# A change to a kernel

A Trainium2 kernel in Tile for eight cores. Each change is traced through the code before it is run; then its result is given, and at the end why.

## The inputs

From the reference program:

~~~python
kernel_name = 'mk_xattn_ffn_d2_seqx_r8_54e696'
~~~

The reference program's inputs, by name, type and shape, before any split over the cores:

~~~text
x: bfloat16 [32, 128, 128]
ctx_1024: bfloat16 [32, 128, 128]
L0_xattn_w_q: bfloat16 [128, 128]
L0_xattn_b_q: bfloat16 [128]
L0_xattn_w_k: bfloat16 [128, 128]
L0_xattn_b_k: bfloat16 [128]
L0_xattn_w_v: bfloat16 [128, 128]
L0_xattn_b_v: bfloat16 [128]
L0_xattn_w_o: bfloat16 [128, 128]
L0_xattn_b_o: bfloat16 [128]
L0_ffn_gate_w: bfloat16 [8, 128]
L0_ffn_expert_w: bfloat16 [8, 128, 128]
L1_xattn_Wq: bfloat16 [128, 128]
L1_xattn_bq: bfloat16 [128]
L1_xattn_Wk: bfloat16 [128, 128]
L1_xattn_bk: bfloat16 [128]
L1_xattn_Wv: bfloat16 [128, 128]
L1_xattn_bv: bfloat16 [128]
L1_xattn_Wo: bfloat16 [128, 128]
L1_xattn_bo: bfloat16 [128]
L1_ffn_router_w: bfloat16 [128, 8]
L1_ffn_gate_proj: bfloat16 [8, 128, 352]
L1_ffn_up_proj: bfloat16 [8, 128, 352]
L1_ffn_down_proj: bfloat16 [8, 352, 128]
~~~

## The kernel

This version passes the check below.

~~~python
import heapq
import numpy as np
import concourse.bass as bass
import concourse.tile as tile
from concourse import mybir
BF = mybir.dt.bfloat16
FH = mybir.dt.float16
F32 = mybir.dt.float32
U32 = mybir.dt.uint32
ACTF = mybir.ActivationFunctionType
ALU = mybir.AluOpType
PSUM = bass.MemoryType.PSUM
NB = 4
P = 128
H = 16
DH = 8
E = 8
F = 352
SCALE = float(1.0 / np.sqrt(8.0))
def input_shard_spec():
    ax = ("core_a", "core_b", "hbm")
    return {"x": (ax, None, None), "ctx_1024": (ax, None, None)}
def kernel(tc, ins, outs):
    nc = tc.nc
    out = outs[0]
    x_d, ctx_d = ins["x"], ins["ctx_1024"]
    hm = ((np.arange(P)[:, None] // DH) % 4 == np.arange(4)[None, :]).astype(np.float32)
    cst_d = nc.inline_tensor(np.concatenate([hm, np.tile(np.arange(8, dtype=np.float32), (P, 1))], axis=1), "c_f32")
    with (
        tc.tile_pool(name="const", bufs=1) as cp,
        tc.tile_pool(name="work", bufs=4) as wp,
        tc.tile_pool(name="ps", bufs=8, space=PSUM) as ps,
    ):
        def gen(shape, dt=F32):
            return ps.tile(shape, dt, name="g", tag="g")
        def wk(shape, dt, name, bufs=None):
            if bufs is None:
                return wp.tile(shape, dt, name=name, tag=name)
            return wp.tile(shape, dt, name=name, tag=name, bufs=bufs)
        cx = cp.tile([P, NB, P], BF, name="cx")
        nc.scalar.dma_start(out=cx[:], in_=ctx_d.rearrange("b t d -> t b d"))
        xb = cp.tile([P, NB, P], BF, name="xb")
        nc.sync.dma_start(out=xb[:], in_=x_d.rearrange("b t d -> t b d"))
        w0 = cp.tile([P, 4, P], BF, name="w0")
        names0 = ["L0_xattn_w_q", "L0_xattn_w_k", "L0_xattn_w_v", "L0_xattn_w_o"]
        nc.scalar.dma_start(out=w0[:, 1, :], in_=ins[names0[1]][:, :])
        cst = cp.tile([P, 12], F32, name="cst")
        nc.sync.dma_start(out=cst[:], in_=cst_d[:])
        hmask = cst[:, 0:4]
        iota8 = cst[:, 4:12]
        nc.sync.dma_start(out=w0[:, 0, :], in_=ins[names0[0]][:, :])
        nc.sync.dma_start(out=w0[:, 2, :], in_=ins[names0[2]][:, :])
        nc.sync.dma_start(out=w0[:, 3, :], in_=ins[names0[3]][:, :])
        bo = cp.tile([P, 2, P], BF, name="bo")
        nc.sync.dma_start(out=bo[:, 0, :], in_=ins["L0_xattn_b_o"][:].partition_broadcast(P))
        gw = cp.tile([E, P], BF, name="gw")
        nc.sync.dma_start(out=gw[:], in_=ins["L0_ffn_gate_w"][:, :])
        ew = cp.tile([P, E, P], BF, name="ew")
        nc.sync.dma_start(out=ew[:], in_=ins["L0_ffn_expert_w"].rearrange("e f h -> f e h"))
        w1 = cp.tile([P, 4, P], BF, name="w1")
        for i, n in enumerate(["L1_xattn_Wq", "L1_xattn_Wk", "L1_xattn_Wv", "L1_xattn_Wo"]):
            nc.sync.dma_start(out=w1[:, i, :], in_=ins[n][:, :])
        nc.sync.dma_start(out=bo[:, 1, :], in_=ins["L1_xattn_bo"][:].partition_broadcast(P))
        rw = cp.tile([P, E], BF, name="rw")
        nc.sync.dma_start(out=rw[:], in_=ins["L1_ffn_router_w"][:, :])
        wg = cp.tile([P, E * F + 32], BF, name="wg")
        wu = cp.tile([P, E * F + 32], BF, name="wu")
        nc.sync.dma_start(out=wg[:, :E * F].rearrange("d (e f) -> d e f", e=E),
                          in_=ins["L1_ffn_gate_proj"].rearrange("e d f -> d e f"))
        nc.sync.dma_start(out=wu[:, :E * F].rearrange("d (e f) -> d e f", e=E),
                          in_=ins["L1_ffn_up_proj"].rearrange("e d f -> d e f"))
        wd = cp.tile([P, E, 3, P], BF, name="wd")
        dn = ins["L1_ffn_down_proj"]
        nc.sync.dma_start(out=wd[:, :, 0, :], in_=dn[:, 0:128, :].rearrange("e f d -> f e d"))
        nc.sync.dma_start(out=wd[:, :, 1, :], in_=dn[:, 128:256, :].rearrange("e f d -> f e d"))
        nc.sync.dma_start(out=wd[:96, :, 2, :], in_=dn[:, 256:352, :].rearrange("e f d -> f e d"))
        with tc.manual_schedule(engines={mybir.EngineType.PE, mybir.EngineType.Activation, mybir.EngineType.DVE, mybir.EngineType.Pool}):
            zero = cp.tile([P, 512], BF, name="zero")
            idb = cp.tile([P, P], BF, name="idb")
            idh = cp.tile([P, P], FH, name="idh")
            mhalf = cp.tile([P, NB], F32, name="mhalf")
            pb = cp.tile([P, 4], BF, name="pb")
            pbf = cp.tile([P, 4], F32, name="pbf")
            nc.vector.memset(zero[:], 0.0)
            nc.vector.memset(idb[:], 1.0)
            nc.vector.memset(mhalf[:], -0.5)
            nc.gpsimd.affine_select(out=idb[:], in_=idb[:], pattern=[[-1, P]], compare_op=ALU.is_equal, fill=0.0,
                                    base=0, channel_multiplier=1)
            for i, n in enumerate(["L0_xattn_b_q", "L0_xattn_b_v", "L1_xattn_bq", "L1_xattn_bv"]):
                nc.gpsimd.dma_start(out=pb[:, i:i + 1], in_=ins[n][:].unsqueeze(1))
            nc.vector.tensor_copy(idh[:], idb[:])
            warm = gen([P, 512])
            for _ in range(7):
                nc.tensor.matmul(warm[:], lhsT=zero[:, 0:P], rhs=zero[:], start=True, stop=True)
            cxT = cp.tile([P, NB, P], BF, name="cxT")
            w0T = cp.tile([P, 4, P], BF, name="w0T")
            W = [[w0T[:, i, :] for i in range(4)], [w1[:, i, :] for i in range(4)]]
            xn0 = cp.tile([P, NB, P], FH, name="xn0")
            xnT = cp.tile([P, NB, P], FH, name="xnT")
            mv0 = cp.tile([P, NB, 2], F32, name="mv0")
            rs0 = cp.tile([P, NB], F32, name="rs0")
            KT, V = [None] * 2, [None] * 2
            KT[0] = cp.tile([P, 4, NB * P], FH, name="ktm0")
            KT[1] = cp.tile([P, 4, NB * P], FH, name="ktm1")
            V[0] = cp.tile([P, NB, H, DH + 1], FH, name="v0")
            V[1] = cp.tile([P, NB, H, DH + 1], FH, name="v1")
            def stats0(b):
                st = wk([P, 6], F32, "st")
                nc.vector.bn_stats(out=st[:], in_=xb[:, b, :])
                nc.vector.bn_aggr(out=mv0[:, b, :], in_=st[:])
            def rstd0(b0, b1):
                nc.vector.tensor_scalar(rs0[:, b0:b1], mv0[:, b0:b1, 1], 1e-5, None, ALU.add)
                nc.gpsimd.tensor_tensor(rs0[:, b0:b1], rs0[:, b0:b1], mhalf[:, b0:b1], ALU.pow)
            def norm0(b):
                nc.vector.tensor_scalar(xn0[:, b, :], xb[:, b, :], mv0[:, b, 0:1], rs0[:, b:b + 1], ALU.subtract, ALU.mult)
            def transposed(src_aps, ident, dt):
                tp = gen([P, len(src_aps), P], dt)
                for i, s in enumerate(src_aps):
                    nc.tensor.transpose(tp[:, i, :], s, ident)
                return tp
            stats0(0)
            rstd0(0, 1)
            t_cx = transposed([cx[:, b, :] for b in range(NB)], idb[:], BF)
            nc.scalar.copy(cxT[:], t_cx[:])
            t_wk = transposed([w0[:, 1, :]], idb[:], BF)
            nc.vector.tensor_copy(w0T[:, 1:2, :], t_wk[:])
            t_wq = transposed([w0[:, 0, :]], idb[:], BF)
            nc.vector.tensor_copy(w0T[:, 0:1, :], t_wq[:])
            g_k = gen([P, NB * P])
            nc.tensor.matmul(g_k[:], lhsT=W[0][1], rhs=cxT[:].rearrange("p b t -> p (b t)"), start=True, stop=True)
            norm0(0)
            t_x0 = transposed([xn0[:, 0, :]], idh[:], FH)
            for j in range(2):
                nc.scalar.mul(KT[0][:, j, :], g_k[:], hmask[:, j:j + 1])
            for j in range(2, 4):
                nc.vector.tensor_scalar(KT[0][:, j, :], g_k[:], hmask[:, j:j + 1], None, ALU.mult)
                if j == 2:
                    nc.vector.tensor_copy(xnT[:, 0:1, :], t_x0[:])
            nc.gpsimd.tensor_copy(pbf[:, 0:2], pb[:, 0:2])
            for b in range(1, NB):
                stats0(b)
            rstd0(1, 4)
            t_wv = transposed([w0[:, 2, :]], idb[:], BF)
            nc.scalar.copy(w0T[:, 2:3, :], t_wv[:])
            t_wo = transposed([w0[:, 3, :]], idb[:], BF)
            def setup1():
                yield "P", 0.1
                nc.gpsimd.memset(V[0][:, :, :, DH:DH + 1], 1.0)
                g = gen([P, NB, H, DH])
                for b in range(NB):
                    nc.tensor.matmul(g[:, b, :, :].rearrange("p h d -> p (h d)"), lhsT=cxT[:, b, :], rhs=W[0][2],
                                     start=True, stop=True)
                for b in range(1, NB):
                    norm0(b)
                yield "V", 0.7
                t_x = transposed([xn0[:, b, :] for b in range(1, NB)], idh[:], FH)
                yield "P", 0.3
                nc.vector.tensor_copy(xnT[:, 1:NB, :], t_x[:])
                yield "V", 0.3
                nc.vector.tensor_copy(V[0][:, :, :, 0:DH], g[:])
                yield "V", 0.6
                nc.scalar.copy(w0T[:, 3:4, :], t_wo[:])
                yield "A", 0.2
            ewT = cp.tile([P, E, P], BF, name="ewT")
            gwT = cp.tile([P, E], BF, name="gwT")
            cmask = cp.tile([P, P], BF, name="cmask")
            def setup2():
                yield None, 2.0
                tp = gen([P, E], BF)
                nc.tensor.transpose(tp[:], gw[:], idb[:E, :E])
                nc.vector.tensor_copy(gwT[:], tp[:])
                nc.gpsimd.memset(cmask[:], 0.0)
                nc.gpsimd.affine_select(out=cmask[:], in_=cmask[:], pattern=[[1, P]], compare_op=ALU.is_ge, fill=-30000.0,
                                        base=0, channel_multiplier=-1)
                nc.gpsimd.tensor_copy(pbf[:, 2:4], pb[:, 2:4])
                nc.gpsimd.memset(wg[:, E * F:], 0.0)
                nc.gpsimd.memset(wu[:, E * F:], 0.0)
                yield "G", 1.0
                for k in range(2):
                    tp = gen([P, 4, P], BF)
                    for i in range(4):
                        nc.tensor.transpose(tp[:, i, :], ew[:, 4 * k + i, :], idb[:])
                    yield "P", 0.45
                    nc.vector.tensor_copy(ewT[:, 4 * k:4 * k + 4, :], tp[:])
                    yield "V", 0.33
                kt = cp.tile([P, NB * P], FH, name="kt1")
                g = gen([P, NB * P])
                nc.tensor.matmul(g[:], lhsT=W[1][1], rhs=cxT[:].rearrange("p b t -> p (b t)"), start=True, stop=True)
                yield "P", 0.43
                nc.scalar.copy(kt[:], g[:])
                yield "A", 0.48
                for j in range(4):
                    nc.vector.tensor_scalar(KT[1][:, j, :], kt[:], hmask[:, j:j + 1], None, ALU.mult)
                    yield "V", 0.26
                nc.gpsimd.memset(V[1][:, :, :, DH:DH + 1], 1.0)
                g = gen([P, NB, H, DH])
                for b in range(NB):
                    nc.tensor.matmul(g[:, b, :, :].rearrange("p h d -> p (h d)"), lhsT=cxT[:, b, :], rhs=W[1][2],
                                     start=True, stop=True)
                yield "P", 0.43
                nc.scalar.copy(V[1][:, :, :, 0:DH], g[:])
                yield "A", 0.48
            def layernorm(src, dst):
                st = wk([P, 6], F32, "st")
                nc.vector.bn_stats(out=st[:], in_=src)
                mv = wk([P, 2], F32, "mv")
                yield "V", 0.2
                nc.vector.bn_aggr(out=mv[:], in_=st[:])
                yield "V", 0.08
                rs = wk([P, 1], F32, "rs")
                nc.gpsimd.tensor_scalar(rs[:], mv[:, 1:2], 1e-5, None, ALU.add)
                nc.gpsimd.tensor_tensor(rs[:], rs[:], mhalf[:, 0:1], ALU.pow)
                yield "G", 0.78
                nc.vector.tensor_scalar(dst, src, mv[:, 0:1], rs[:], ALU.subtract, ALU.mult)
                yield "V", 0.3
            def attention(l, b, xT):
                q = gen([P, P])
                nc.tensor.matmul(q[:], lhsT=W[l][0], rhs=xT, start=True, stop=True)
                yield "P", 0.11
                qT = wk([P, P], FH, "qT")
                nc.vector.tensor_scalar(qT[:], q[:], pbf[:, 2 * l:2 * l + 1], None, ALU.add)
                yield "V", 0.26
                pr = wk([P, H, P], BF, "pr")
                for hf in range(2):
                    ss = []
                    for k in range(2):
                        s = gen([P, 4, P])
                        if l == 1:
                            nc.tensor.matmul(s[:], lhsT=idb[:], rhs=cmask[:].unsqueeze(1).broadcast_to([P, 4, P]),
                                             start=True, stop=False, skip_group_check=True)
                        ss.append(s)
                    for j in range(4):
                        for k in range(2):
                            r = slice(64 * hf + 32 * k, 64 * hf + 32 * k + 32)
                            nc.tensor.matmul(ss[k][:, j, :], lhsT=KT[l][r, j, b * P:(b + 1) * P], rhs=qT[r, :],
                                             start=(l == 0), stop=True, skip_group_check=True)
                    yield "P", 0.6 + 0.6 * l
                    for k in range(2):
                        g4 = 2 * hf + k
                        nc.scalar.activation(pr[:, 4 * g4:4 * g4 + 4, :], ss[k][:], ACTF.Exp, scale=SCALE)
                        yield "A", 0.48
                o = gen([P, H, DH + 1])
                for h in range(H):
                    nc.tensor.matmul(o[:, h, :], lhsT=pr[:, h, :], rhs=V[l][:, b, h, :], start=True, stop=True)
                yield "P", 0.43
                rc = wk([P, H], F32, "rc")
                nc.vector.reciprocal(rc[:], o[:, :, DH])
                on = wk([P, H, DH], FH, "on")
                nc.vector.tensor_tensor(on[:], o[:, :, 0:DH], rc[:].unsqueeze(2).broadcast_to([P, H, DH]), ALU.mult)
                yield "V", 0.5
                tp = gen([P, P], FH)
                nc.tensor.transpose(tp[:], on[:].rearrange("p h d -> p (h d)"), idh[:])
                yield "P", 0.11
                oT = wk([P, P], FH, "oT")
                nc.vector.tensor_scalar(oT[:], tp[:], pbf[:, 2 * l + 1:2 * l + 2], None, ALU.add)
                yield "V", 0.2
                y = gen([P, P])
                nc.tensor.matmul(y[:], lhsT=idb[:], rhs=bo[:, l, :], start=True, stop=False)
                if l == 0:
                    nc.tensor.matmul(y[:], lhsT=idb[:], rhs=xb[:, b, :], start=False, stop=False)
                nc.tensor.matmul(y[:], lhsT=oT[:], rhs=W[l][3], start=False, stop=True)
                yield "P", 0.33
                return y
            def transpose1(src, dst):
                tp = gen([P, P], FH)
                nc.tensor.transpose(tp[:], src, idh[:])
                yield "P", 0.11
                nc.scalar.copy(dst, tp[:])
                yield "A", 0.16
            def spread(w8, xn, dst):
                dg = wk([P, E, P], FH, "dg")
                for k in range(2):
                    nc.gpsimd.affine_select(out=dg[:, 4 * k:4 * k + 4, :], in_=w8[:, 4 * k:4 * k + 4].unsqueeze(2).broadcast_to([P, 4, P]),
                                            pattern=[[0, 4], [-1, P]], compare_op=ALU.is_equal, fill=0.0, base=0, channel_multiplier=1)
                yield "G", 1.16
                for k in range(2):
                    g = gen([P, 4, P])
                    nc.tensor.matmul(g[:].rearrange("p e t -> p (e t)"), lhsT=xn,
                                     rhs=dg[:, 4 * k:4 * k + 4, :].rearrange("p e t -> p (e t)"), start=True, stop=True)
                    yield "P", 0.43
                    if k == 0:
                        nc.scalar.copy(dst[:, 4 * k:4 * k + 4, :], g[:])
                        yield "A", 0.48
                    else:
                        nc.vector.tensor_copy(dst[:, 4 * k:4 * k + 4, :], g[:])
                        yield "V", 0.6
            x3 = cp.tile([P, NB, P], F32, name="x3")
            x3nT = cp.tile([P, NB, P], FH, name="x3nT")
            xw = [cp.tile([P, E, 2, P], FH, name="xw%d" % i) for i in range(2)]
            fin = cp.tile([P, NB, P], BF, name="fin")
            state = {"exp": 0, "router": 0}
            def batch(b):
                y = yield from attention(0, b, xnT[:, b, :])
                x1 = wk([P, P], F32, "x1")
                nc.scalar.copy(x1[:], y[:])
                xn = wk([P, P], FH, "xn")
                yield from layernorm(y[:], xn[:])
                xT = wk([P, P], FH, "xT")
                yield from transpose1(xn[:], xT[:])
                gs = gen([P, E])
                nc.tensor.matmul(gs[:], lhsT=xT[:], rhs=gwT[:], start=True, stop=True)
                yield "P", 0.05
                m8 = wk([P, 8], F32, "m8")
                nc.vector.max(out=m8[:], in_=gs[:])
                yield "V", 0.1
                i8 = wk([P, 8], U32, "i8")
                nc.vector.max_index(out=i8[:], in_max=m8[:], in_values=gs[:])
                yield "V", 0.1
                oh = wk([P, E], FH, "oh")
                nc.vector.tensor_tensor(oh[:], iota8, i8[:, 0:1].broadcast_to([P, E]), ALU.is_equal)
                yield "V", 0.1
                xe = wk([P, E, P], FH, "xe")
                yield from spread(oh[:], xn[:], xe)
                y = gen([P, P])
                nc.tensor.matmul(y[:], lhsT=xT[:], rhs=idh[:], start=True, stop=False)
                for e in range(E):
                    nc.tensor.matmul(y[:], lhsT=xe[:, e, :], rhs=ewT[:, e, :], start=False, stop=(e == E - 1))
                yield "P", 0.9
                x2 = wk([P, P], F32, "x2")
                nc.vector.tensor_tensor(x2[:], y[:], x1[:], ALU.add)
                yield "V", 0.2
                xn = wk([P, P], FH, "xn")
                yield from layernorm(x2[:], xn[:])
                xT = wk([P, P], FH, "xT")
                yield from transpose1(xn[:], xT[:])
                y = yield from attention(1, b, xT[:])
                nc.vector.tensor_tensor(x3[:, b, :], y[:], x2[:], ALU.add)
                yield "V", 0.2
                state["exp"] += 1
                xn = wk([P, P], FH, "xn")
                yield from layernorm(x3[:, b, :], xn[:])
                yield from transpose1(xn[:], x3nT[:, b, :])
                rs = gen([P, E])
                nc.tensor.matmul(rs[:], lhsT=x3nT[:, b, :], rhs=rw[:], start=True, stop=True)
                yield "P", 0.05
                m8 = wk([P, 8], F32, "m8")
                nc.vector.max(out=m8[:], in_=rs[:])
                yield "V", 0.1
                df = wk([P, 2], F32, "df")
                nc.vector.tensor_tensor(df[:, 0:1], m8[:, 0:1], m8[:, 1:2], ALU.subtract)
                nc.scalar.activation(df[:, 1:2], df[:, 0:1], ACTF.Tanh, scale=0.5)
                i8 = wk([P, 8], U32, "i8")
                nc.vector.max_index(out=i8[:], in_max=m8[:], in_values=rs[:])
                yield "V", 0.15
                oh2 = wk([P, 2, E], F32, "oh2")
                nc.vector.tensor_tensor(oh2[:], iota8.unsqueeze(1).broadcast_to([P, 2, E]),
                                        i8[:, 0:2].unsqueeze(2).broadcast_to([P, 2, E]), ALU.is_equal)
                hd = wk([P, 2, E], F32, "hd")
                yield "V", 0.1
                nc.vector.tensor_tensor(hd[:, 0, :], oh2[:, 0, :], oh2[:, 1, :], ALU.subtract)
                nc.vector.tensor_tensor(hd[:, 1, :], oh2[:, 0, :], oh2[:, 1, :], ALU.add)
                yield "V", 0.2
                w8f = wk([P, E], F32, "w8f")
                nc.vector.scalar_tensor_tensor(w8f[:], hd[:, 0, :], df[:, 1:2], hd[:, 1, :], ALU.mult, ALU.add)
                yield "V", 0.1
                w8 = wk([P, E], FH, "w8")
                nc.vector.tensor_scalar(w8[:], w8f[:], 0.5, None, ALU.mult)
                yield "V", 0.1
                yield from spread(w8[:], xn[:], xw[b // 2][:, :, b % 2, :])
                state["router"] += 1
            def moe(hf):
                while state["exp"] < NB or state["router"] < 2 * hf + 2:
                    yield None, 0.3
                xT = x3nT[:, 2 * hf:2 * hf + 2, :].rearrange("p b t -> p (b t)")
                pend = None
                y = None
                def down(u, hh):
                    for k in range(2):
                        e, i = divmod(2 * u + k, 3)
                        kk = 96 if i == 2 else 128
                        for t in range(2):
                            nc.tensor.matmul(y[:, t, :], lhsT=hh[:kk, k, 128 * t:128 * t + 128], rhs=wd[:kk, e, i, :],
                                             start=(u == 0 and k == 0 and t == 0), stop=(u == 11 and k == 1), skip_group_check=True)
                for u in range(12):
                    gp = gen([P, 2, 256])
                    for k in range(2):
                        e, i = divmod(2 * u + k, 3)
                        c = e * F + 128 * i
                        nc.tensor.matmul(gp[:, k, :], lhsT=wg[:, c:c + 128], rhs=xT, start=True, stop=True)
                    sg = wk([P, 2, 256], FH, "sg", 3)
                    nc.scalar.activation(sg[:], gp[:], ACTF.Silu)
                    up = gen([P, 2, 256])
                    for k in range(2):
                        e, i = divmod(2 * u + k, 3)
                        c = e * F + 128 * i
                        nc.tensor.matmul(up[:, k, :], lhsT=wu[:, c:c + 128],
                                         rhs=xw[hf][:, e, :, :].rearrange("p b t -> p (b t)"), start=True, stop=True)
                    yield "P", 0.55
                    hh = wk([P, 2, 256], FH, "hh", 4)
                    nc.vector.tensor_tensor(hh[:], up[:], sg[:], ALU.mult)
                    if pend is not None:
                        if y is None:
                            y = gen([P, 2, P])
                        down(*pend)
                        yield "P", 0.3
                    pend = (u, hh)
                down(*pend)
                nc.vector.tensor_tensor(fin[:, 2 * hf:2 * hf + 2, :], y[:], x3[:, 2 * hf:2 * hf + 2, :], ALU.add)
            free = {"P": 0.0, "A": 0.0, "V": 0.0, "G": 0.0, None: 0.0}
            heap = [(0.0, 8, setup1()), (0.0, 9, setup2())] + [(2.4 * b, b, batch(b)) for b in range(NB)] + [(1.0, 10, moe(0)), (1.0, 11, moe(1))]
            heapq.heapify(heap)
            while heap:
                t, k, gen_ = heapq.heappop(heap)
                try:
                    e, dt = next(gen_)
                except StopIteration:
                    continue
                if e == "P":
                    dt *= 0.6
                done = (t if e is None else max(t, free[e])) + dt
                free[e] = done
                heapq.heappush(heap, (done + 0.17, k, gen_))
        every = cp.tile([P, 8, NB * P], BF, name="every")
        with tc.collective(replica_groups=[list(range(8))], shared_outs=[every[:]], sems=1) as cc:
            (recv,) = cc.sems
            cc.remote_dma_broadcast_einops(every[:], fin[:].rearrange("p b d -> p (b d)"), remote_sem=recv, repeat="R p f -> S p R f")
            cc.wait_inc(recv, 16, acquire=[every[:]])
        nc.sync.dma_start(out=out.rearrange("(r b) t d -> t r b d", r=8),
                          in_=every[:].rearrange("p r (b d) -> p r b d", b=NB))
~~~

## The check

Each version is built for the chip and then run in the instruction-level simulator with its race detector on. The run must end, and the outputs must be finite and agree with the reference within bounds. A version can fail by a data race, a semaphore race, a deadlock, NaN or inf, wrong values, a read of memory that it has not written, or a refusal by the build. The simulator fills memory that was never written with NaN and refuses most reads of bytes that still belong to an earlier tile. Tile gives a tile its slot at its first write; tiles of one tag take their slots in the order in which the code first writes them, while other ready work may be reordered; a deadlock over slots is found when the kernel is built.

## Change 1, to the kernel above

~~~diff
--- before.py
+++ after.py
@@ -143,23 +143,30 @@
             t_wv = transposed([w0[:, 2, :]], idb[:], BF)
             nc.scalar.copy(w0T[:, 2:3, :], t_wv[:])
             t_wo = transposed([w0[:, 3, :]], idb[:], BF)
+            state = {"exp": 0, "router": 0}
+            def need(*keys):
+                while not all(state.get(k) for k in keys):
+                    yield None, 0.05
             def setup1():
-                yield "P", 0.1
                 nc.gpsimd.memset(V[0][:, :, :, DH:DH + 1], 1.0)
                 g = gen([P, NB, H, DH])
                 for b in range(NB):
                     nc.tensor.matmul(g[:, b, :, :].rearrange("p h d -> p (h d)"), lhsT=cxT[:, b, :], rhs=W[0][2],
                                      start=True, stop=True)
+                yield "P", 0.4
+                nc.vector.tensor_copy(V[0][:, :, :, 0:DH], g[:])
+                state["v0"] = 1
+                yield "V", 0.6
                 for b in range(1, NB):
                     norm0(b)
-                yield "V", 0.7
+                    yield "V", 0.22, "run"
                 t_x = transposed([xn0[:, b, :] for b in range(1, NB)], idh[:], FH)
-                yield "P", 0.3
+                yield "P", 0.2
                 nc.vector.tensor_copy(xnT[:, 1:NB, :], t_x[:])
+                state["xnT"] = 1
                 yield "V", 0.3
-                nc.vector.tensor_copy(V[0][:, :, :, 0:DH], g[:])
-                yield "V", 0.6
                 nc.scalar.copy(w0T[:, 3:4, :], t_wo[:])
+                state["wo"] = 1
                 yield "A", 0.2
             ewT = cp.tile([P, E, P], BF, name="ewT")
             gwT = cp.tile([P, E], BF, name="gwT")
@@ -169,6 +176,7 @@
                 tp = gen([P, E], BF)
                 nc.tensor.transpose(tp[:], gw[:], idb[:E, :E])
                 nc.vector.tensor_copy(gwT[:], tp[:])
+                state["gw"] = 1
                 nc.gpsimd.memset(cmask[:], 0.0)
                 nc.gpsimd.affine_select(out=cmask[:], in_=cmask[:], pattern=[[1, P]], compare_op=ALU.is_ge, fill=-30000.0,
                                         base=0, channel_multiplier=-1)
@@ -182,6 +190,7 @@
                         nc.tensor.transpose(tp[:, i, :], ew[:, 4 * k + i, :], idb[:])
                     yield "P", 0.45
                     nc.vector.tensor_copy(ewT[:, 4 * k:4 * k + 4, :], tp[:])
+                    state["ew%d" % k] = 1
                     yield "V", 0.33
                 kt = cp.tile([P, NB * P], FH, name="kt1")
                 g = gen([P, NB * P])
@@ -199,6 +208,7 @@
                                      start=True, stop=True)
                 yield "P", 0.43
                 nc.scalar.copy(V[1][:, :, :, 0:DH], g[:])
+                state["kv1"] = 1
                 yield "A", 0.48
             def layernorm(src, dst):
                 st = wk([P, 6], F32, "st")
@@ -216,13 +226,17 @@
             def attention(l, b, xT):
                 q = gen([P, P])
                 nc.tensor.matmul(q[:], lhsT=W[l][0], rhs=xT, start=True, stop=True)
-                yield "P", 0.11
+                yield "P", 0.06
                 qT = wk([P, P], FH, "qT")
-                nc.vector.tensor_scalar(qT[:], q[:], pbf[:, 2 * l:2 * l + 1], None, ALU.add)
-                yield "V", 0.26
+                if l == 0:
+                    nc.vector.tensor_scalar(qT[:], q[:], pbf[:, 2 * l:2 * l + 1], None, ALU.add)
+                    yield "V", 0.26
+                else:
+                    nc.scalar.activation(qT[:], q[:], ACTF.Identity, bias=pbf[:, 2 * l:2 * l + 1])
+                    yield "A", 0.25
                 pr = wk([P, H, P], BF, "pr")
+                ss = []
                 for hf in range(2):
-                    ss = []
                     for k in range(2):
                         s = gen([P, 4, P])
                         if l == 1:
@@ -232,17 +246,19 @@
                     for j in range(4):
                         for k in range(2):
                             r = slice(64 * hf + 32 * k, 64 * hf + 32 * k + 32)
-                            nc.tensor.matmul(ss[k][:, j, :], lhsT=KT[l][r, j, b * P:(b + 1) * P], rhs=qT[r, :],
+                            nc.tensor.matmul(ss[2 * hf + k][:, j, :], lhsT=KT[l][r, j, b * P:(b + 1) * P], rhs=qT[r, :],
                                              start=(l == 0), stop=True, skip_group_check=True)
-                    yield "P", 0.6 + 0.6 * l
-                    for k in range(2):
-                        g4 = 2 * hf + k
-                        nc.scalar.activation(pr[:, 4 * g4:4 * g4 + 4, :], ss[k][:], ACTF.Exp, scale=SCALE)
-                        yield "A", 0.48
-                o = gen([P, H, DH + 1])
-                for h in range(H):
-                    nc.tensor.matmul(o[:, h, :], lhsT=pr[:, h, :], rhs=V[l][:, b, h, :], start=True, stop=True)
-                yield "P", 0.43
+                    yield ("P", 0.4 + 0.5 * l) if hf == 0 else ("P", 0.4 + 0.5 * l, "bg")
+                o = None
+                for g4 in range(4):
+                    nc.scalar.activation(pr[:, 4 * g4:4 * g4 + 4, :], ss[g4][:], ACTF.Exp, scale=SCALE)
+                    yield ("A", 0.48, "run") if g4 < 3 else ("A", 0.48)
+                    if o is None:
+                        yield from need("kv1" if l else "v0")
+                        o = gen([P, H, DH + 1])
+                    for h in range(4 * g4, 4 * g4 + 4):
+                        nc.tensor.matmul(o[:, h, :], lhsT=pr[:, h, :], rhs=V[l][:, b, h, :], start=True, stop=True)
+                    yield ("P", 0.12) if g4 == 3 else ("P", 0.12, "bg")
                 rc = wk([P, H], F32, "rc")
                 nc.vector.reciprocal(rc[:], o[:, :, DH])
                 on = wk([P, H, DH], FH, "on")
@@ -250,72 +266,81 @@
                 yield "V", 0.5
                 tp = gen([P, P], FH)
                 nc.tensor.transpose(tp[:], on[:].rearrange("p h d -> p (h d)"), idh[:])
-                yield "P", 0.11
-                oT = wk([P, P], FH, "oT")
-                nc.vector.tensor_scalar(oT[:], tp[:], pbf[:, 2 * l + 1:2 * l + 2], None, ALU.add)
-                yield "V", 0.2
                 y = gen([P, P])
                 nc.tensor.matmul(y[:], lhsT=idb[:], rhs=bo[:, l, :], start=True, stop=False)
                 if l == 0:
                     nc.tensor.matmul(y[:], lhsT=idb[:], rhs=xb[:, b, :], start=False, stop=False)
+                yield "P", 0.18
+                oT = wk([P, P], FH, "oT")
+                if l == 0:
+                    nc.vector.tensor_scalar(oT[:], tp[:], pbf[:, 2 * l + 1:2 * l + 2], None, ALU.add)
+                    yield "V", 0.2
+                else:
+                    nc.scalar.activation(oT[:], tp[:], ACTF.Identity, bias=pbf[:, 2 * l + 1:2 * l + 2])
+                    yield "A", 0.25
+                yield from need("wo")
                 nc.tensor.matmul(y[:], lhsT=oT[:], rhs=W[l][3], start=False, stop=True)
-                yield "P", 0.33
+                yield "P", 0.06
                 return y
             def transpose1(src, dst):
                 tp = gen([P, P], FH)
                 nc.tensor.transpose(tp[:], src, idh[:])
-                yield "P", 0.11
+                yield "P", 0.06
                 nc.scalar.copy(dst, tp[:])
                 yield "A", 0.16
-            def spread(w8, xn, dst):
+            def diagonals(w8):
                 dg = wk([P, E, P], FH, "dg")
                 for k in range(2):
                     nc.gpsimd.affine_select(out=dg[:, 4 * k:4 * k + 4, :], in_=w8[:, 4 * k:4 * k + 4].unsqueeze(2).broadcast_to([P, 4, P]),
                                             pattern=[[0, 4], [-1, P]], compare_op=ALU.is_equal, fill=0.0, base=0, channel_multiplier=1)
-                yield "G", 1.16
-                for k in range(2):
-                    g = gen([P, 4, P])
-                    nc.tensor.matmul(g[:].rearrange("p e t -> p (e t)"), lhsT=xn,
-                                     rhs=dg[:, 4 * k:4 * k + 4, :].rearrange("p e t -> p (e t)"), start=True, stop=True)
-                    yield "P", 0.43
-                    if k == 0:
-                        nc.scalar.copy(dst[:, 4 * k:4 * k + 4, :], g[:])
-                        yield "A", 0.48
-                    else:
-                        nc.vector.tensor_copy(dst[:, 4 * k:4 * k + 4, :], g[:])
-                        yield "V", 0.6
+                    yield ("G", 0.58, "run") if k == 0 else ("G", 0.58)
+                return dg
             x3 = cp.tile([P, NB, P], F32, name="x3")
             x3nT = cp.tile([P, NB, P], FH, name="x3nT")
             xw = [cp.tile([P, E, 2, P], FH, name="xw%d" % i) for i in range(2)]
             fin = cp.tile([P, NB, P], BF, name="fin")
-            state = {"exp": 0, "router": 0}
             def batch(b):
+                if b:
+                    yield from need("xnT")
                 y = yield from attention(0, b, xnT[:, b, :])
                 x1 = wk([P, P], F32, "x1")
                 nc.scalar.copy(x1[:], y[:])
+                yield "A", 0.16, "bg"
                 xn = wk([P, P], FH, "xn")
                 yield from layernorm(y[:], xn[:])
                 xT = wk([P, P], FH, "xT")
                 yield from transpose1(xn[:], xT[:])
+                yield from need("gw", "ew0", "ew1")
                 gs = gen([P, E])
                 nc.tensor.matmul(gs[:], lhsT=xT[:], rhs=gwT[:], start=True, stop=True)
                 yield "P", 0.05
                 m8 = wk([P, 8], F32, "m8")
                 nc.vector.max(out=m8[:], in_=gs[:])
-                yield "V", 0.1
+                yield "V", 0.08
                 i8 = wk([P, 8], U32, "i8")
                 nc.vector.max_index(out=i8[:], in_max=m8[:], in_values=gs[:])
-                yield "V", 0.1
+                ys = wk([P, E, P], FH, "xe")
+                yv = []
+                for k in range(2):
+                    g = gen([P, 4, P])
+                    nc.tensor.matmul(g[:].rearrange("p e t -> p (e t)"), lhsT=xT[:],
+                                     rhs=ewT[:, 4 * k:4 * k + 4, :].rearrange("p e t -> p (e t)"), start=True, stop=True)
+                    yv.append(g)
+                yield "P", 0.43, "bg"
+                yield "V", 0.08
                 oh = wk([P, E], FH, "oh")
                 nc.vector.tensor_tensor(oh[:], iota8, i8[:, 0:1].broadcast_to([P, E]), ALU.is_equal)
-                yield "V", 0.1
-                xe = wk([P, E, P], FH, "xe")
-                yield from spread(oh[:], xn[:], xe)
+                yield "V", 0.08
+                nc.scalar.copy(ys[:, 0:4, :], yv[0][:])
+                yield "A", 0.48, "bg"
+                nc.vector.tensor_copy(ys[:, 4:8, :], yv[1][:])
+                yield "V", 0.6, "bg"
+                dg = yield from diagonals(oh[:])
                 y = gen([P, P])
-                nc.tensor.matmul(y[:], lhsT=xT[:], rhs=idh[:], start=True, stop=False)
+                nc.tensor.matmul(y[:], lhsT=idh[:], rhs=xn[:], start=True, stop=False)
                 for e in range(E):
-                    nc.tensor.matmul(y[:], lhsT=xe[:, e, :], rhs=ewT[:, e, :], start=False, stop=(e == E - 1))
-                yield "P", 0.9
+                    nc.tensor.matmul(y[:], lhsT=dg[:, e, :], rhs=ys[:, e, :], start=False, stop=(e == E - 1))
+                yield "P", 0.5
                 x2 = wk([P, P], F32, "x2")
                 nc.vector.tensor_tensor(x2[:], y[:], x1[:], ALU.add)
                 yield "V", 0.2
@@ -323,6 +348,7 @@
                 yield from layernorm(x2[:], xn[:])
                 xT = wk([P, P], FH, "xT")
                 yield from transpose1(xn[:], xT[:])
+                yield from need("kv1")
                 y = yield from attention(1, b, xT[:])
                 nc.vector.tensor_tensor(x3[:, b, :], y[:], x2[:], ALU.add)
                 yield "V", 0.2
@@ -335,28 +361,40 @@
                 yield "P", 0.05
                 m8 = wk([P, 8], F32, "m8")
                 nc.vector.max(out=m8[:], in_=rs[:])
-                yield "V", 0.1
+                yield "V", 0.08
+                i8 = wk([P, 8], U32, "i8")
+                nc.vector.max_index(out=i8[:], in_max=m8[:], in_values=rs[:])
                 df = wk([P, 2], F32, "df")
                 nc.vector.tensor_tensor(df[:, 0:1], m8[:, 0:1], m8[:, 1:2], ALU.subtract)
+                yield "V", 0.2
                 nc.scalar.activation(df[:, 1:2], df[:, 0:1], ACTF.Tanh, scale=0.5)
-                i8 = wk([P, 8], U32, "i8")
-                nc.vector.max_index(out=i8[:], in_max=m8[:], in_values=rs[:])
-                yield "V", 0.15
+                yield "A", 0.1, "bg"
                 oh2 = wk([P, 2, E], F32, "oh2")
                 nc.vector.tensor_tensor(oh2[:], iota8.unsqueeze(1).broadcast_to([P, 2, E]),
                                         i8[:, 0:2].unsqueeze(2).broadcast_to([P, 2, E]), ALU.is_equal)
                 hd = wk([P, 2, E], F32, "hd")
+                nc.gpsimd.tensor_tensor(hd[:, 0, :], oh2[:, 0, :], oh2[:, 1, :], ALU.subtract)
+                nc.gpsimd.tensor_tensor(hd[:, 1, :], oh2[:, 0, :], oh2[:, 1, :], ALU.add)
                 yield "V", 0.1
-                nc.vector.tensor_tensor(hd[:, 0, :], oh2[:, 0, :], oh2[:, 1, :], ALU.subtract)
-                nc.vector.tensor_tensor(hd[:, 1, :], oh2[:, 0, :], oh2[:, 1, :], ALU.add)
-                yield "V", 0.2
+                yield "G", 0.35
                 w8f = wk([P, E], F32, "w8f")
                 nc.vector.scalar_tensor_tensor(w8f[:], hd[:, 0, :], df[:, 1:2], hd[:, 1, :], ALU.mult, ALU.add)
-                yield "V", 0.1
                 w8 = wk([P, E], FH, "w8")
                 nc.vector.tensor_scalar(w8[:], w8f[:], 0.5, None, ALU.mult)
-                yield "V", 0.1
-                yield from spread(w8[:], xn[:], xw[b // 2][:, :, b % 2, :])
+                yield "V", 0.3
+                dg = yield from diagonals(w8[:])
+                for k in range(2):
+                    g = gen([P, 4, P])
+                    nc.tensor.matmul(g[:].rearrange("p e t -> p (e t)"), lhsT=xn[:],
+                                     rhs=dg[:, 4 * k:4 * k + 4, :].rearrange("p e t -> p (e t)"), start=True, stop=True)
+                    yield "P", 0.22
+                    dst = xw[b // 2][:, 4 * k:4 * k + 4, b % 2, :]
+                    if k == 0:
+                        nc.scalar.copy(dst, g[:])
+                        yield "A", 0.48, "bg"
+                    else:
+                        nc.vector.tensor_copy(dst, g[:])
+                        yield "V", 0.6
                 state["router"] += 1
             def moe(hf):
                 while state["exp"] < NB or state["router"] < 2 * hf + 2:
@@ -402,14 +440,12 @@
             while heap:
                 t, k, gen_ = heapq.heappop(heap)
                 try:
-                    e, dt = next(gen_)
+                    e, dt, *kind = next(gen_)
                 except StopIteration:
                     continue
-                if e == "P":
-                    dt *= 0.6
                 done = (t if e is None else max(t, free[e])) + dt
                 free[e] = done
-                heapq.heappush(heap, (done + 0.17, k, gen_))
+                heapq.heappush(heap, (t if kind == ["bg"] else done if kind == ["run"] else done + 0.17, k, gen_))
         every = cp.tile([P, 8, NB * P], BF, name="every")
         with tc.collective(replica_groups=[list(range(8))], shared_outs=[every[:]], sems=1) as cc:
             (recv,) = cc.sems
~~~

### Trace

1. The hunks in order:
- `state` moves up and `need` is new. `setup1` is reordered: the V0 copy comes earlier, the norms later, and flags `v0`, `xnT` and `wo` are set.
- `setup2` sets `gw`, `ew0`, `ew1` and `kv1`.
- `attention` keeps four PSUM tiles in `ss` (tag `g`, 8 banks), interleaves the exps with the `o` matmuls, and opens `y` before `oT`. For `l == 1`, qT and oT move to ScalarE.
- `spread` becomes `diagonals` (tag `dg`). The first FFN multiplies by `ewT` first, into `ys` (tag `xe`), then by the diagonals.
- `hd` moves to GpSimd, and the `xw` writes are inlined.
- The emission loop takes an optional `kind` and drops the 0.6 factor.

2. Build-time Python. `e, dt, *kind = next(gen_)` accepts pairs and triples. `yield ("P", ...) if hf == 0 else (...)` yields one tuple. Heap keys 0–3 and 8–11 are distinct, so generators are never compared. Could `need` poll for ever? Each poll moves its key by 0.05 + 0.17, and the flags are set in `setup1` and `setup2`, which wait on no flag. The polling ends.

3. Reads before writes, in emission order.
- Batches 1–3 wait for `xnT`; batch 0 reads `xnT[:, 0:1, :]`, copied before the loop.
- `V[0]` is read after `need("v0")`, and its ones column is set in the first step of `setup1`.
- `w0T[:, 3]` is read after `need("wo")`.
- `gwT` and `ewT` are read after `need("gw", "ew0", "ew1")`.
- `KT[1]`, `V[1]`, `cmask` and `pbf[:, 2:4]` are all emitted in `setup2` before `kv1`, and layer 1 waits for it.
This guarding is stricter than before.

4. First FFN values. `ewT[:, e, :]` is [h, f]. `lhsT=xT`, `rhs=ewT[...]` gives xn·ewT_e as [t, (e f)], 4·128 = 512 fp32, one bank. `dg[:, e, :]` is diagonal with the one-hot, so its transpose times `ys[:, e, :]` keeps the chosen expert's row. The residual `lhsT=idh, rhs=xn[:]` gives xn, as `xT.T @ I` did. `ys` is rounded to fp16, a small error. The `y` group has start on its first matmul and stop at e = 7.

5. Second router. `dst = xw[b // 2][:, 4k:4k+4, b % 2, :]` is [P, 4, P], matching `g`, and k = 0, 1 cover all eight experts. `hd` on GpSimd reads and writes only SBUF. The Identity activations read PSUM and take a [P, 1] fp32 bias from SBUF. No new GpSimd operand is in PSUM, in line with the Trainium skill's PSUM page.

6. Accumulation bits. In `o`, each head is one start/stop matmul on its own nine columns. As the PSUM page states, a start clears bits of the bank and not data, so splitting the heads into four bursts leaves earlier heads intact. `y` stays open across the oT step. Can another start clear it? A `g` tile fills one bank and live tiles do not share one, so no. Scores use `ss[2 * hf + k]`, one row group per bank for each hf and k. For layer 1 the mask starts the bank and later writes add.

7. SBUF tags with four bufs. Per batch, `xn`, `xT`, `dg`, `xe`, `pr`, `qT` and `oT` each have at most one live tile: xn's first tile dies at the `y` matmul before the second is written. Four batches need four slots.

8. PSUM slots are the serious question: can eight banks run out with every holder waiting behind the blocked PE write? Emulate the heap, live banks only. At start only `t_wo` lives. Batch 0: q at 0, first `ss` pair at 0.66, second pair at 1.23, exp 0 at once, then `o` at 1.71; with `t_x` at 2.06 the count is 5. `setup1` copies `t_wo` at about 2.9.

9. Middle stretch. Near 4.8: batch 1's s2, s3, o; batch 0's tp, y; batch 2's q: 6. Near 6.3: o of batch 1, y of batch 0, the KT1 bank, four scores of batch 2: 7. Near 7.2: y, s2, s3, o, tp, y, q: 7. Near 9.9: y of batch 1, two scores and o of batch 3, tp and y of batch 2, the V1 bank, gs: about 8. Batch 0 then adds two expert banks after `max_index`, by which time an exp and the oT read have released some.

10. Layer 1, where ScalarE is loaded and two batches bunch. Batch A may hold three scores and `o`, batch B four scores, and another batch a `y`: 9. Does PE then wait for ever? The blocked write would be B's last score bank. The `"bg"` yield re-queues B at the same t, so B's exp of s0 is the next emission; it reads a bank whose writers precede the block, and earlier ScalarE work depends on earlier PE work. s0 frees and PE goes on. An excess of two with unlucky ScalarE order is not seen in these counts, but they are rounded.

11. MoE. `moe` starts after `exp` reaches 4, so no scores live then: two `y`, two `up`, a `gp` and router banks fit. `state["router"] < 2 * hf + 2` counts batches, not which ones. Could batch 2 finish before batch 1, leaving `xw[0]` half unwritten? The starts are 2.4 apart, the work is equal and engine time is taken in pop order, so overtaking is not expected.

12. Race side. `x1` on ScalarE and `bn_stats` on VectorE read the same `y` bank; the skill's PSUM page makes simultaneous reads a collision, but Tile orders same-bank pairs. The `yv` banks are read by separate engines, one each.

13. Weighing. Values, guards and operand rules hold. The riskiest new access is the four-bank `ss` with `o` over eight banks; the exp emitted at the same t after the last score write closes it in the traced interleavings. A slot deadlock remains the main alternative. The forecast is a pass.

Verdict before the run: it passes the check (chance of passing: 69 in 100).

### Result

The version passed the check.

## Why change 1 passed

A near version read memory that it had not written, or went out of bounds:

~~~text
concourse.bass_interp.WorkerFailure: Worker process crashed during simulation: 1 (exit code 1), 2 (exit code 1), 3 (exit code 1), 4 (exit code 1), 5 (exit code 1), 6 (exit code 1), 7 (exit code 1), 8 (exit code 1)
Worker 1 raised RuntimeError: Attempt to read data for sbuf tensor v0_169 (id: 32) accessed memory that's partially uninitialized
(The other workers' errors are in this exception's `raised`, and on stderr.)
~~~

From that version to this one (the hunks that bear on the fault; 6 others are left out):

~~~diff
--- before.py
+++ after.py
@@ -144,6 +144,9 @@
             nc.scalar.copy(w0T[:, 2:3, :], t_wv[:])
             t_wo = transposed([w0[:, 3, :]], idb[:], BF)
+            state = {"exp": 0, "router": 0}
+            def need(*keys):
+                while not all(state.get(k) for k in keys):
+                    yield None, 0.05
             def setup1():
-                yield "P", 0.1
                 nc.gpsimd.memset(V[0][:, :, :, DH:DH + 1], 1.0)
                 g = gen([P, NB, H, DH])
@@ -151,14 +154,18 @@
                     nc.tensor.matmul(g[:, b, :, :].rearrange("p h d -> p (h d)"), lhsT=cxT[:, b, :], rhs=W[0][2],
                                      start=True, stop=True)
+                yield "P", 0.4
+                nc.vector.tensor_copy(V[0][:, :, :, 0:DH], g[:])
+                state["v0"] = 1
+                yield "V", 0.6
                 for b in range(1, NB):
                     norm0(b)
-                yield "V", 0.7
+                    yield "V", 0.22, "run"
                 t_x = transposed([xn0[:, b, :] for b in range(1, NB)], idh[:], FH)
-                yield "P", 0.3
+                yield "P", 0.2
                 nc.vector.tensor_copy(xnT[:, 1:NB, :], t_x[:])
+                state["xnT"] = 1
                 yield "V", 0.3
-                nc.vector.tensor_copy(V[0][:, :, :, 0:DH], g[:])
-                yield "V", 0.6
                 nc.scalar.copy(w0T[:, 3:4, :], t_wo[:])
+                state["wo"] = 1
                 yield "A", 0.2
             ewT = cp.tile([P, E, P], BF, name="ewT")
@@ -245,4 +255,5 @@
                     yield ("A", 0.48, "run") if g4 < 3 else ("A", 0.48)
                     if o is None:
+                        yield from need("kv1" if l else "v0")
                         o = gen([P, H, DH + 1])
                     for h in range(4 * g4, 4 * g4 + 4):
@@ -288,6 +300,7 @@
             xw = [cp.tile([P, E, 2, P], FH, name="xw%d" % i) for i in range(2)]
             fin = cp.tile([P, NB, P], BF, name="fin")
-            state = {"exp": 0, "router": 0}
             def batch(b):
+                if b:
+                    yield from need("xnT")
                 y = yield from attention(0, b, xnT[:, b, :])
                 x1 = wk([P, P], F32, "x1")
~~~

The easiest place to break is the `o` matmuls that read `V[0]`. They now follow the first exp, where the kernel before the change wrote them after all four. Tile orders a read only after writes traced before it, so emission order decides.

In the near version the heap gives batch 0's first `o` burst key 1.71. `setup1` copies `V[0]` only after the norms, `t_x` and the `xnT` copy, at about 2.57. By 1.71 only the ones column has a traced write, by `nc.gpsimd.memset(V[0][:, :, :, DH:DH + 1], 1.0)`. The message fits: `v0_169` is "partially uninitialized". It does not name the instruction, but the `o` matmul is the only one in the code that reads `V[0]`.

This version drops `yield "P", 0.1` and puts the copy right after the V matmuls. It is emitted at 0.63, before 1.71. `yield from need("kv1" if l else "v0")` forbids the order in any case, because `state["v0"] = 1` follows the copy. At 1.71 the flag is already set, so this poll does not spin.

Another guard does act. The `xnT` copy has slipped to 2.43, and batch 1 starts at 2.4, so `need("xnT")` makes it poll. Without that line its q matmul would be emitted first (not run).

On a chip. No chip run of this version is shown, and a pass in the simulator leaves that open.

The trace in hindsight. Step 3 decided it: `V[0]` "is read after `need("v0")`", with the copy traced before the flag. Recounts agree for step 2 (0.05 + 0.17 per poll) and, by emission, step 8 (five banks at 2.06: `t_wo`, `t_x`, two scores, `o`). Step 9's list of six near 4.8 holds too, counted by emission, as in step 8: batch 1's s2 still counts, since its exp is emitted at 4.81, after batch 2's q at 4.8.

Step 13 ranks the four-bank `ss` as "The riskiest new access"; the near run broke at `V[0]`, and the trace never compared the emission times 0.63 and 1.71. The later counts of step 9 and the nine of step 10 are rounded estimates. The result settles that doubt for this build: no slot deadlock. It also settles step 11's "overtaking is not expected" as far as the outputs show.

To carry over. When a change lets a consumer be emitted earlier among interleaved generators, work out from the heap keys whether each producer's write is emitted first, and look for a flag set after that write which the consumer polls.
